# A change to a kernel

A Trainium2 kernel in Tile for eight cores. Each change is traced through the code before it is run; then its result is given, and at the end why.

## The reference

~~~python
import numpy as np
import jax
import jax.numpy as jnp
def _softmax(x, axis=-1):
    return jax.nn.softmax(x, axis=axis)
def _gelu(x):
    return jax.nn.gelu(x, approximate=True)
def _silu(x):
    return jax.nn.silu(x)
def _sigmoid(x):
    return jax.nn.sigmoid(x)
def _layernorm(x, axis=-1, eps=1e-05):
    m = jnp.mean(x, axis=axis, keepdims=True)
    v = jnp.var(x, axis=axis, keepdims=True)
    return (x - m) / jnp.sqrt(v + eps)
def _scatter_add(tgt, idx, src, axis=0):
    return tgt.at[idx].add(src)
def _segment_sum(src, seg, n):
    return jax.ops.segment_sum(src, seg, n)
kernel_name = 'mk_cond_resid_d2_seqx_r4_c0d4d3'
def setup_float32(seed: int=0):
    np.random.seed(seed)
    _w = jnp.asarray
    def _rec_inputs():
        import jax
        import jax.numpy as jnp
        _rk = jax.random.key(0)
        x = -0.0003929 + 0.9999 * jax.random.normal(jax.random.fold_in(_rk, 1), (64, 64, 256), jnp.float32)
        _lenS = 64 - jax.random.randint(jax.random.fold_in(_rk, 7), (64,), 0, max(1, 64 // 4) + 1, jnp.int32)
        _lenS2 = 64 - jax.random.randint(jax.random.fold_in(_rk, 8), (64,), 0, max(1, 64 // 4) + 1, jnp.int32)
        cond_1024 = 0.00782532 + 1.00527 * jax.random.normal(jax.random.fold_in(_rk, 11), (64, 256), jnp.float32)
        return (x, cond_1024)
    x, cond_1024 = _rec_inputs()
    def _L0_cond_setup():
        import jax, jax.numpy as jnp
        import numpy as np
        EPS = 1e-08
        key = jax.random.key(0)
        ks = jax.random.split(key, 8)
        B, S, D, H = (8, 512, 256, 256)
        scale = 1.0 / np.sqrt(D)
        return {'input_seq': jax.random.normal(ks[0], (B, S, D), dtype=jnp.float32), 'initial_hidden': jax.random.normal(ks[1], (B, H), dtype=jnp.float32), 'W_f': jax.random.normal(ks[2], (H, D), dtype=jnp.float32) * scale, 'b_f': jnp.zeros((H,), dtype=jnp.float32), 'W_i': jax.random.normal(ks[3], (H, D), dtype=jnp.float32) * scale, 'b_i': jnp.zeros((H,), dtype=jnp.float32), 'W_h': jax.random.normal(ks[4], (H, D), dtype=jnp.float32) * scale, 'b_h': jnp.zeros((H,), dtype=jnp.float32)}
    _L0_cond_all = _L0_cond_setup()
    _L0_cond_in = {k: v for k, v in _L0_cond_all.items() if k in ('W_f', 'b_f', 'W_i', 'b_i', 'W_h', 'b_h')}
    del _L0_cond_all
    def _L1_cond_setup():
        import jax, jax.numpy as jnp
        import numpy as np
        N, T, D, H = (128, 128, 256, 256)
        key = jax.random.key(0)
        k1, k2, k3, k4 = jax.random.split(key, 4)
        x = jax.random.normal(k1, (N, T, D), dtype=jnp.float32)
        h0 = jax.random.normal(k2, (N, H), dtype=jnp.float32)
        Wx = jax.random.normal(k3, (D, H), dtype=jnp.float32) / np.sqrt(D)
        Wh = jax.random.normal(k4, (H, H), dtype=jnp.float32) / np.sqrt(H)
        b = jnp.zeros((H,), dtype=jnp.float32)
        return {'x': x, 'h0': h0, 'Wx': Wx, 'Wh': Wh, 'b': b}
    _L1_cond_all = _L1_cond_setup()
    _L1_cond_in = {k: v for k, v in _L1_cond_all.items() if k in ('Wx', 'Wh', 'b')}
    del _L1_cond_all
    return {'x': x, 'cond_1024': cond_1024, 'L0_cond_W_f': _L0_cond_in['W_f'], 'L0_cond_b_f': _L0_cond_in['b_f'], 'L0_cond_W_i': _L0_cond_in['W_i'], 'L0_cond_b_i': _L0_cond_in['b_i'], 'L0_cond_W_h': _L0_cond_in['W_h'], 'L0_cond_b_h': _L0_cond_in['b_h'], 'L1_cond_Wx': _L1_cond_in['Wx'], 'L1_cond_Wh': _L1_cond_in['Wh'], 'L1_cond_b': _L1_cond_in['b']}
def reference_float32(x, cond_1024, L0_cond_W_f, L0_cond_b_f, L0_cond_W_i, L0_cond_b_i, L0_cond_W_h, L0_cond_b_h, L1_cond_Wx, L1_cond_Wh, L1_cond_b):
    import jax
    import jax.numpy as jnp
    def _L0_cond_ref(input_seq, initial_hidden, W_f, b_f, W_i, b_i, W_h, b_h):
        import jax, jax.numpy as jnp
        import numpy as np
        EPS = 1e-08
        forget_gate = jax.nn.sigmoid(jnp.einsum('bsd,hd->bsh', input_seq, W_f) + b_f)
        input_gate = jax.nn.sigmoid(jnp.einsum('bsd,hd->bsh', input_seq, W_i) + b_i)
        gate_sum = forget_gate + input_gate + EPS
        forget_norm = forget_gate / gate_sum
        input_norm = input_gate / gate_sum
        candidate = jnp.einsum('bsd,hd->bsh', input_seq, W_h) + b_h
        new_info = input_norm * candidate
        log_ret = jnp.log(forget_norm + EPS)
        log_cumprod = jnp.cumsum(log_ret, axis=1)
        B, _, H = log_cumprod.shape
        padded = jnp.concatenate([jnp.zeros((B, 1, H), dtype=log_cumprod.dtype), log_cumprod], axis=1)
        scaling = jnp.exp(log_cumprod[:, -1:, :] - padded[:, :-1, :])
        hidden = jnp.cumsum(scaling * new_info, axis=1)
        hidden = hidden + jnp.exp(log_cumprod) * initial_hidden[:, None, :]
        return hidden
    def _L1_cond_ref(x, h0, Wx, Wh, b):
        import jax, jax.numpy as jnp
        import numpy as np
        N, T, D, H = (128, 128, 256, 256)
        xp = jnp.einsum('ntd,dh->nth', x, Wx) + b
        def step(prev_h, xp_t):
            next_h = jnp.tanh(xp_t + prev_h @ Wh)
            return (next_h, next_h)
        _, h = jax.lax.scan(step, h0, jnp.swapaxes(xp, 0, 1))
        return jnp.swapaxes(h, 0, 1)
    x = x + _L0_cond_ref(x, cond_1024, L0_cond_W_f, L0_cond_b_f, L0_cond_W_i, L0_cond_b_i, L0_cond_W_h, L0_cond_b_h)
    x = x + _L1_cond_ref(x, cond_1024, L1_cond_Wx, L1_cond_Wh, L1_cond_b)
    return x
_drawn_inputs = setup_float32
def setup_float32(seed=0):
    import zlib
    import numpy as np
    out = dict(_drawn_inputs(seed))
    spreads = {'L0_cond_b_f': (0.0, 0.8),
     'L0_cond_b_i': (0.0, 0.8),
     'L0_cond_b_h': (0.0, 0.8),
     'L1_cond_b': (0.0, 0.1)}
    factors = {}
    for name, (base, spread) in spreads.items():
        noise = np.random.default_rng([zlib.crc32(name.encode()), seed]).standard_normal(out[name].shape)
        drawn = base * np.exp(spread * noise) if base else spread * noise
        out[name] = jnp.asarray(drawn.astype(out[name].dtype))
    for name, factor in factors.items():
        out[name] = (out[name] * factor).astype(out[name].dtype)
    return out
def setup_inputs():
    return {k: jnp.asarray(v).astype(jnp.bfloat16) for k, v in setup_float32(0).items()}
def reference(**inputs):
    out = reference_float32(**{k: v.astype(jnp.float32) for k, v in inputs.items()})
    return jax.tree.map(lambda v: v.astype(jnp.bfloat16), out)
~~~

## The kernel

This version passes the check below.

~~~python
import concourse.bass as bass
import concourse.tile as tile
from concourse import mybir
BF = mybir.dt.bfloat16
F32 = mybir.dt.float32
AF = mybir.ActivationFunctionType
OP = mybir.AluOpType
ET = mybir.EngineType
EPS = 1e-8
EA, EB = 199 / 128 * 2.0 ** -14, 221 / 128 * 2.0 ** -14
B = 8
CHUNKS = [(0, 4), (4, 8), (8, 16), (16, 32), (32, 48), (48, 64)]
OUTS = [(0, 16), (16, 32), (32, 44), (44, 52), (52, 58), (58, 62), (62, 64)]
EARLY = 8
def input_shard_spec():
    c = ("core_a", "core_b", "hbm")
    return {"x": (c, None, None), "cond_1024": (c, None)}
def flat(t):
    return t.rearrange("p a b -> p (a b)")
def kernel(tc, ins, outs):
    nc = tc.nc
    out = outs[0]
    x, cond = ins["x"], ins["cond_1024"]
    groups = [list(range(8))]
    with (
        tc.sbuf_pool(name="sb", bufs=1) as sb,
        tc.psum_pool(name="pxp", bufs=2) as pxp,
        tc.psum_pool(name="pw", bufs=2) as pw,
        tc.psum_pool(name="pc", bufs=1) as pc,
        tc.manual_schedule(engines={ET.PE, ET.Activation, ET.DVE, ET.Pool, ET.SP}),
    ):
        T = lambda shape, dt, name: sb.tile(shape, dt, name=name)
        V, A, G, P = nc.vector, nc.scalar, nc.gpsimd, nc.tensor
        def psx(shape, dt, name, tag):
            return pxp.tile(shape, dt, name=name, tag=tag)
        def mm(o, l, r, start, stop):
            P.matmul(o, l, r, start=start, stop=stop, skip_group_check=True)
        x_n = T([128, 4, 256], BF, "x_n")
        w_n = {g: T([128, 2, 256], BF, "wn_" + g) for g in "fih"}
        wx, wh = T([128, 2, 256], BF, "wx"), T([128, 2, 256], BF, "wh")
        cnd = T([8, 256], BF, "cnd")
        bA, bB = T([128, 128], BF, "bA"), T([128, 128], BF, "bB")
        ident, warm = T([128, 128], BF, "ident"), T([128, 128], BF, "warm")
        tiny = T([128, 1], F32, "tiny")
        ea, eb = T([128, 128], BF, "ea"), T([128, 256], BF, "eb")
        def ldw(eng, dst, name):
            eng.dma_start(out=dst[:], in_=ins[name][:, :].rearrange("(c p) d -> p c d", p=128))
        def ldb(eng, dst, row, name):
            eng.dma_start(out=dst[row:row + 2, :], in_=ins[name][:].rearrange("(c p) -> c p", p=128))
        V.memset(warm[:], 0.0)
        V.memset(bA[:], 0.0)
        V.memset(ident[:], 1.0)
        V.memset(tiny[:], 0.0)
        V.memset(bB[:], 0.0)
        ldb(G, bA, 0, "L0_cond_b_f")
        ldb(G, bA, 2, "L0_cond_b_i")
        G.affine_select(out=ident[:], in_=ident[:], compare_op=OP.is_equal, fill=0.0, base=0,
                        pattern=[[-1, 128]], channel_multiplier=1)
        xr = x[:, :, :].rearrange("b (h q) d -> (b h) q d", q=4)
        ldw(nc.sync, w_n["f"], "L0_cond_W_f")
        ldw(A, w_n["i"], "L0_cond_W_i")
        nc.sync.dma_start(out=x_n[:, 0:2, :], in_=xr[:, 0:2, :])
        nc.sync.dma_start(out=x_n[:, 2:4, :], in_=xr[:, 2:4, :])
        ldw(nc.sync, w_n["h"], "L0_cond_W_h")
        ldw(nc.sync, wx, "L1_cond_Wx")
        ldw(nc.sync, wh, "L1_cond_Wh")
        ldb(nc.sync, bB, 0, "L0_cond_b_h")
        nc.sync.dma_start(out=cnd[:], in_=cond[:, :])
        ldb(G, bB, 2, "L1_cond_b")
        A.activation(tiny[:], tiny[:], AF.Sigmoid)
        V.memset(ea[:], 0.0)
        V.memset(ea[0:1, :], EA)
        V.memset(eb[:], EB)
        gpad, dg, pg = (T([128, 145], F32, n) for n in ("gpad", "dg", "pg"))
        V.memset(gpad[:], 0.0)
        V.memset(dg[:], 0.0)
        V.memset(dg[:, 9::9], 1.0)
        pads = {}
        for key, w in [(min(i, 3), t1 - t0 + 1) for i, (t0, t1) in enumerate(CHUNKS[:4])]:
            eng = V if w < 17 else G
            pads[key] = d = {"dr": T([128, 16 * w + 1], F32, f"dr{key}"), "mk": T([128, 16, w], F32, f"mk{key}"),
                           "df": T([128, 16, w], F32, f"df{key}"),
                           "wp": T([128, 16, w], F32, f"wp{key}")}
            eng.memset(d["dr"][:], 0.0)
            if key == 0:
                eng.memset(d["dr"][:, w::w], 1.0)
            eng.memset(d["mk"][:], 1.0)
            eng.memset(d["mk"][:, :, 0], 0.0)
            eng.memset(d["df"][:], 0.0)
            eng.memset(d["wp"][:, :, 0], 0.0)
        x1 = T([128, 2, 64, 8], BF, "x1")
        xtb = T([128, 2, 64, 8], BF, "xtb")
        H = T([128, 2, 64, 8], BF, "H")
        tails = [T([128, 2, 128], BF, n) for n in ("x1_t", "H_t", "x_t")]
        for t in tails:
            G.memset(t[:], 0.0)
        tail = lambda part: tails[part][:, :, 0:16].rearrange("p c (b u) -> p c b u", u=2)
        def hv(j, t):
            return H[:, j, t, :] if t < 62 else tail(1)[:, j, :, t - 62]
        afs = {}
        for i in (0, 1, 2, 3):
            w = CHUNKS[i][1] - CHUNKS[i][0] + 1
            afs[i] = T([128, 16 * w + 1], F32, f"af{i}")
            G.memset(afs[i][:, 0::w], 0.0)
        wps = psx([128, 128], F32, "wps", "xp0")
        for i in range(18):
            mm(wps[:], warm[:], warm[:], True, True)
        xT = T([128, 4, 2, 128], BF, "xT")
        wT = {}
        xps_ = {}
        def tx(q, eng):
            ps = psx([128, 2, 128], BF, "xT_ps", "xp0" if q == 3 else "xp1")
            for dc in range(2):
                P.transpose(ps[:, dc, :], x_n[:, q, dc * 128:(dc + 1) * 128], ident[:])
            xps_[q] = ps
            if eng is A:
                A.copy(xT[:, q], ps[:])
            elif eng is V:
                V.tensor_copy(xT[:, q], ps[:])
        def tw(g, eng):
            ps = psx([128, 2, 256], BF, "wT_ps", "xp0")
            for hc in range(2):
                for dc in range(2):
                    P.transpose(ps[:, dc, hc * 128:(hc + 1) * 128], w_n[g][:, hc, dc * 128:(dc + 1) * 128], ident[:])
            wT[g] = T([128, 2, 256], BF, "wT_" + g)
            if eng is A:
                A.copy(wT[g][:], ps[:])
            else:
                eng.tensor_copy(wT[g][:], ps[:])
        def rows(g, n, rep):
            return ident[:, g:g + n].unsqueeze(2).to_broadcast([128, n, rep])
        s_all, n_all = T([128, 4, 256], F32, "s_all"), T([128, 4, 256], F32, "n_all")
        sg = T([128, 4, 512], BF, "sg")
        m2, n2 = T([128, 2, 256], F32, "m2"), T([128, 2, 256], F32, "n2")
        m4, n4 = T([128, 16, 16], F32, "m4"), T([128, 16, 16], F32, "n4")
        gp, sp = {}, {}
        cps = pc.tile([128, 4, 2, 128], F32, name="cps")
        bcol = T([128, 4], F32, "bcol")
        gp = {}
        def g_bias(q, g):
            pool, tag = (pxp, f"xp{g}") if q % 2 else (pw, "w")
            gp[q, g] = pool.tile([128, 2, 128], F32, name="gps", tag=tag)
            if (q, g) != (1, 0):
                mm(gp[q, g][:], bA[:], rows(2 * g, 2, 128), True, False)
        def gate(q, g):
            if (q, g) not in gp:
                g_bias(q, g)
            ps = gp[q, g]
            own = (q, g) == (1, 0)
            for hc in range(2):
                for dc in range(2):
                    mm(ps[:, hc, :], wT["fi"[g]][:, dc, hc * 128:(hc + 1) * 128], xT[:, q, dc, :], own and dc == 0, dc == 1)
            o = sg[:, q, g * 256:(g + 1) * 256]
            if own:
                for hc in range(2):
                    A.activation(o[:, hc * 128:(hc + 1) * 128], ps[:, hc, :], AF.Sigmoid, bias=bcol[:, hc:hc + 1])
            else:
                A.activation(o, flat(ps[:]), AF.Sigmoid)
        def fi(q):
            return sg[:, q, 0:256], sg[:, q, 256:512]
        def s_(q):
            fg, ig = fi(q)
            V.scalar_tensor_tensor(s_all[:, q], ig, EPS, fg, OP.add, OP.add)
        def s_pe(q):
            sp[q] = pw.tile([128, 256], F32, name="sps", tag="w")
            for l, r, a, z in ((ea[:], eb[:], True, False), (ident[:], fi(q)[0], False, False), (ident[:], fi(q)[1], False, True)):
                mm(sv(q), l, r, a, z)
        def sv(q):
            return s_all[:, q] if q < 2 else sp[q][:]
        def n_(q):
            V.scalar_tensor_tensor(n_all[:, q], sv(q), EPS, fi(q)[0], OP.mult, OP.add)
        def mul(eng, o, a, b):
            eng.tensor_tensor(o, a, b, OP.mult)
        wT["h"] = T([128, 2, 256], BF, "wT_h")
        def twh(hc, eng):
            ps = psx([128, 2, 128], BF, "wT_ps", "xp0")
            for dc in range(2):
                P.transpose(ps[:, dc, :], w_n["h"][:, hc, dc * 128:(dc + 1) * 128], ident[:])
            if eng is not None:
                eng.copy(wT["h"][:, :, hc * 128:(hc + 1) * 128], ps[:])
            return ps
        tw("f", V)
        tw("i", V)
        tx(0, A)
        tx(1, A)
        g_bias(0, 0)
        g_bias(0, 1)
        mm(cps[:, 0, 0, 0:4], bA[:], ident[:, 0:4], True, True)
        V.tensor_copy(bcol[:], cps[:, 0, 0, 0:4])
        es = T([128, 256], F32, "es")
        gate(0, 0)
        gate(0, 1)
        tx(2, V)
        gate(1, 0)
        s_(0)
        G.tensor_scalar(es[:], s_all[:, 0], EPS, 0.0, OP.mult, OP.add)
        G.tensor_tensor(n_all[:, 0], es[:], fi(0)[0], OP.add)
        gate(1, 1)
        tx(3, V)
        s_(1)
        for q in (2, 3):
            for g in range(2):
                gate(q, g)
        wh_ps = [twh(0, None), None]
        def whc(hc, eng):
            (A.copy if eng is A else V.tensor_copy)(wT["h"][:, :, hc * 128:(hc + 1) * 128], wh_ps[hc][:])
        n_(1)
        mul(V, m2[:, 0], s_all[:, 0], s_all[:, 1])
        mul(G, n2[:, 0], n_all[:, 0], n_all[:, 1])
        s_pe(2)
        h0_ps = psx([128, 2, 8], BF, "h0_ps", "xp1")
        for c in range(2):
            P.transpose(h0_ps[:, c, :], cnd[:, c * 128:(c + 1) * 128], ident[0:8, 0:8])
        h0 = T([128, 2, 8], BF, "h0")
        wh_ps[1] = twh(1, None)
        s_pe(3)
        sh = psx([128, 4, 16], F32, "sh", "xp1")
        mm(sh[:], ea[:], eb[:, 0:64].rearrange("p (q s) -> p q s", q=4), True, False)
        for g in range(2):
            mm(sh[:], ident[:], sg[:, :, g * 256:(g + 1) * 256].rearrange("p q (s h) -> p q s h", h=16)[:, :, :, 0], False, g == 1)
        lr = T([128, 4, 16, EARLY], F32, "lr")
        rr = {i: T([128, 4, 16, n], F32, f"rr{i}") for i, n in ((1, 1), (2, 2), (3, 4))}
        lr0, r0 = T([128, 4, 16], F32, "lr0"), T([128, 4, 16], F32, "r0")
        lm, g4 = T([128, 16, 16], F32, "lm"), T([128, 16, 16], F32, "g4")
        G.memset(g4[:, :, 0], 1.0)
        whc(0, V)
        mul(V, m2[:, 1], m2[:, 0], sv(2))
        n_(2)
        mul(G, n2[:, 1], n2[:, 0], n_all[:, 2])
        mul(V, flat(m4[:]), m2[:, 1], sv(3))
        n_(3)
        V.memset(lr[:, 0, 0, 1:2], 0.0)
        V.tensor_copy(h0[:], h0_ps[:])
        G.tensor_copy(pads[0]["df"][:, :, 0], flat(h0[:]))
        whc(1, V)
        A.preload_act_table_set("natural_log_exp_and_others")
        A.activation(lr0[:], sh[:], AF.Ln)
        A.activation(lm[:, :, 1:], m4[:, :, 1:], AF.Ln)
        A.activation(r0[:], lr0[:], AF.Exp, scale=-1.0)
        A.activation(m4[:, :, 1:], lm[:, :, 1:], AF.Exp, scale=-1.0)
        A.activation(lr[:, 0:2, :, 1:], s_all[:, 0:2].rearrange("p q (s h) -> p q s h", h=16)[:, :, :, 1:EARLY], AF.Ln)
        for q in (2, 3):
            A.activation(lr[:, q, :, 1:], sv(q).rearrange("p (s h) -> p s h", h=16)[:, :, 1:EARLY], AF.Ln)
        def exps(i, a, b):
            o = CHUNKS[i][0] // 4
            A.activation(rr[i][:, :, :, a - o:b - o], lr[:, :, :, a:b], AF.Exp, scale=-1.0)
        exps(1, 1, 2)
        A.preload_act_table_set("exp_and_others")
        for qq in (0, 2):
            mm(cps[:, qq:qq + 2].rearrange("p q c t -> p c q t"), bB[:], ident[:, 0:2].unsqueeze(2).unsqueeze(3).to_broadcast([128, 2, 2, 128]), True, False)
        for hc in range(2):
            for qq in (0, 2):
                for dc in range(2):
                    mm(cps[:, qq:qq + 2, hc, :], wT["h"][:, dc, hc * 128:(hc + 1) * 128], xT[:, qq:qq + 2, dc, :], False, dc == 1)
        def tv(t, h0_, h1_):
            return t.rearrange("p q (s h) -> p s h q", h=16)[:, :, h0_:h1_, :]
        xTs = xT[:].rearrange("p q c t -> p q (c t)")
        cpv = cps[:].rearrange("p q c t -> p q (c t)")
        x1v = x1[:, :, 0:64, :].rearrange("p c t b -> p c b t")
        pgv = pg[:, 1:145].rearrange("p (s e) -> p s e", e=9)
        PGI = {4: 0, 8: 1, 16: 2, 24: 3, 32: 4, 40: 5, 48: 6, 56: 7, 64: 8}
        st = {"c": flat(h0[:]), "s": None}
        CH = [{} for _ in CHUNKS]
        def q4(t):
            return t.rearrange("p s (h q) -> p s h q", q=4)
        def recip(i):
            t0, t1 = CHUNKS[i]
            a, b = t0 // 4, t1 // 4
            if b > EARLY:
                r = T([128, 16, t1 - t0], F32, f"r{i}")
                V.reciprocal(q4(r[:]), tv(s_all[:], a, b))
                CH[i]["r"] = q4(r[:])
            else:
                CH[i]["r"] = rr[i][:].rearrange("p q s h -> p s h q")
        def afv(i):
            t0, t1 = CHUNKS[i]
            n, a, b = t1 - t0, t0 // 4, t1 // 4
            w = n + 1
            d = CH[i]
            d["af"] = afs.get(i) or T([128, 16 * w + 1], F32, f"af{i}")
            d["v"] = T([128, 16, n], F32, f"v{i}")
            if i > 3:
                G.memset(d["af"][:, 0::w], 0.0)
            af4 = d["af"][:, 0:16 * w].rearrange("p (s w) -> p s w", w=w)[:, :, 1:]
            G.tensor_tensor(q4(af4), tv(n_all[:], a, b), d["r"], OP.mult)
            if i == 1:
                dr(1, G)
            G.tensor_tensor(q4(d["v"][:]), tv(sg[:, :, 256:512], a, b), d["r"], OP.mult)
        def geo(i):
            t0, t1 = CHUNKS[i]
            return CH[i], pads[min(i, 3)], t1 - t0, t0 // 4, t1 // 4, t1 - t0 + 1
        def df(i):
            d, c, n, a, b, w = geo(i)
            V.tensor_copy(c["df"][:, :, 0], flat(h0[:]) if i == 0 else CH[i - 1]["ch"][:, :, CHUNKS[i - 1][1] - CHUNKS[i - 1][0]])
        def dr(i, eng):
            d, c, n, a, b, w = geo(i)
            eng.tensor_copy(c["dr"][:, w::w], pgv[:, :, PGI[CHUNKS[i][1]]])
        def wpp(i):
            d, c, n, a, b, w = geo(i)
            (A.copy if i == 2 else V.tensor_copy)(c["wp"][:, :, 0], CH[i - 1]["cw"][:, :, CHUNKS[i - 1][1] - CHUNKS[i - 1][0]])
        def chs(i):
            d, c, n, a, b, w = geo(i)
            d["ch"] = T([128, 16, w], BF if i in (1, 2) else F32, f"ch{i}")
            with nc.allow_low_precision(reason="matmul operand; the scan's state is float32"):
                V.tensor_tensor_scan(flat(d["ch"][:]), d["af"][:, 0:16 * w], flat(c["df"][:]), 0.0, OP.mult, OP.add)
        def vc(i):
            d, c, n, a, b, w = geo(i)
            V.tensor_tensor(q4(d["v"][:]), q4(d["v"][:]), tv(cpv, a, b), OP.mult)
        def pks(i):
            d, c, n, a, b, w = geo(i)
            d["pk"] = T([128, 16 * w + 1], F32, f"pk{i}")
            V.tensor_tensor_scan(d["pk"][:, 16 * w:0:-1], d["af"][:, 16 * w:0:-1], c["dr"][:, 16 * w:0:-1], 0.0, OP.mult, OP.add)
        def wp(i):
            d, c, n, a, b, w = geo(i)
            V.tensor_tensor(c["wp"][:, :, 1:], d["v"][:], d["pk"][:, 0:16 * w].rearrange("p (s w) -> p s w", w=w)[:, :, 1:], OP.mult)
        def cws(i):
            d, c, n, a, b, w = geo(i)
            d["cw"] = T([128, 16, w], BF if i in (1, 2) else F32, f"cw{i}")
            with nc.allow_low_precision(reason="matmul operand; the scan's state is float32"):
                V.tensor_tensor_scan(flat(d["cw"][:]), flat(c["mk"][:]), flat(c["wp"][:]), 0.0, OP.mult, OP.add)
        def x1s(i, eng=V):
            d, c, n, a, b, w = geo(i)
            t0, t1 = CHUNKS[i]
            hv = lambda t: t[:, :, 1:].rearrange("p (c b) t -> p c b t", b=8)
            eng.tensor_tensor(x1v[:, :, :, t0:t1], hv(d["cw"]), hv(d["ch"]), OP.add)
        d0 = CH[0]
        d0["af"], d0["v"] = afs[0], T([128, 16, 4], F32, "v0")
        r0v = r0[:].rearrange("p q s -> p s q")
        yq, yr, chb = T([128, 16, 1], BF, "yq"), T([128, 16, 3], BF, "yr"), T([128, 16, 5], BF, "chb")
        mul(V, flat(n4[:]), n2[:, 1], n_all[:, 3])
        V.tensor_copy(tiny[:], m4[:, 0, 1:2])
        gp9 = gpad[:, 0:144].rearrange("p (s e) -> p s e", e=9)
        mul(G, afs[0][:, 0:80].rearrange("p (s w) -> p s w", w=5)[:, :, 1:], n_all[:].rearrange("p q (s h) -> p s q h", h=16)[:, :, :, 0], r0v)
        mul(G, d0["v"][:], sg[:, :, 256:512].rearrange("p q (s h) -> p s q h", h=16)[:, :, :, 0], r0v)
        mul(V, g4[:, :, 1:], n4[:, :, 1:], m4[:, :, 1:])
        af0 = afs[0][:, 0:80].rearrange("p (s w) -> p s w", w=5)
        pks(0)
        vc(0)
        mul(V, gp9[:, :, 1:], g4[:, :, 0::2], g4[:, :, 1::2])
        wp(0)
        V.tensor_tensor_scan(pg[:, 144:0:-1], gpad[:, 144:0:-1], dg[:, 144:0:-1], 0.0, OP.mult, OP.add)
        pg4 = pgv[:, :, 0:1].to_broadcast([128, 16, 4])
        c0 = T([128, 16], BF, "c0")
        mul(V, c0[:], af0[:, :, 1], pads[0]["df"][:, :, 0])
        mul(V, yq[:, :, 0], pads[0]["wp"][:, :, 1], pgv[:, :, 0])
        mul(V, yr[:], pads[0]["wp"][:, :, 2:], pg4[:, :, 1:])
        with nc.allow_low_precision(reason="matmul operand; the scan's state is float32"):
            V.tensor_tensor_scan(flat(chb[:]), afs[0][:, 0:80], flat(pads[0]["df"][:]), 0.0, OP.mult, OP.add)
        d0["ch"] = chb
        recip(1)
        afv(1)
        for i in (2, 3):
            dr(i, G)
        pks(1)
        df(1)
        cws(0)
        vc(1)
        def rest(i):
            if i > 3:
                recip(i)
                afv(i)
                dr(i, G)
            if i > 1:
                pks(i)
                vc(i)
            if i > 1:
                wpp(i)
            chs(i)
            if i == 1:
                mul(V, pads[1]["wp"][:, :, 0], d0["cw"][:, :, 4], pgv[:, :, 0])
            wp(i)
            if i + 1 < len(CHUNKS):
                df(i + 1)
            cws(i)
            x1s(i)
        xps = {}
        def xp_bias(i, j):
            t0, t1 = CHUNKS[i]
            xps[i, j] = psx([128, t1 - t0, 8], F32, f"xp{j}", f"xp{j}")
            mm(flat(xps[i, j][:]), bB[:], ident[:, 2 + j:3 + j].to_broadcast([128, (t1 - t0) * 8]), True, False)
        def xp_part(i, j, k, part):
            mm(xps[i, j][:], wx[:, k, j * 128:(j + 1) * 128], CH[i][part][:, k * 8:(k + 1) * 8, 1:].rearrange("p b t -> p t b"), False, False)
        def xp_mm(i, j, k):
            t0, t1 = CHUNKS[i]
            mm(flat(xps[i, j][:]), wx[:, k, j * 128:(j + 1) * 128], flat(x1[:, k, t0:t1, :]), False, False)
        prev = [h0[:, 0, :], h0[:, 1, :]]
        fill = {}
        def at(t, f, *a):
            fill.setdefault(t, []).append(lambda: f(*a))
        def xtv(k, a, b):
            return xT[:, :, k, :].rearrange("p q (b h) -> p h q b", h=16)[:, a:b]
        def xp_x(i, j, k):
            t0, t1 = CHUNKS[i]
            mm(xps[i, j][:].rearrange("p (h q) b -> p h q b", q=4), wx[:, k, j * 128:(j + 1) * 128], xtv(k, t0 // 4, t1 // 4), False, False)
        for i, (t0, t1) in enumerate(CHUNKS[1:], 1):
            far, near = {1: ((1, 1, 2), (3, 3)), 2: ((5, 5, 6), (7, 7)), 3: ((8, 9, 10), (14, 15)), 4: ((20, 21, 22), (30, 31))}.get(
                i, ((t0 - 12, t0 - 11, t0 - 10), (t0 - 3, t0 - 2)))
            at(far[0], xp_bias, i, 0)
            at(far[0], xp_bias, i, 1)
            for j in range(2):
                for k in range(2):
                    at(far[1 + j], xp_x, i, j, k)
            for j in range(2):
                for k in range(2):
                    if i < 3:
                        at(t0 - 2, xp_part, i, j, k, "ch")
                        at(t0 - 1, xp_part, i, j, k, "cw")
                    else:
                        at(near[j], xp_mm, i, j, k)
        JK = [(j, k) for j in range(2) for k in range(2)]
        def wxs(j, k):
            return wx[:, k, j * 128:(j + 1) * 128]
        def xc(i, j, t):
            if i:
                return xps[i, j][:, t - CHUNKS[i][0], :]
            return xq[0, j][:, 0, :] if t == 0 else xq[1, j][:, t - 1, :]
        def step(i, t):
            for n, (j, k) in enumerate(JK):
                for k3 in {(2, 1): (0,), (3, 1): (1,), (3, 2): (0, 1)}.get((t, n), ()):
                    y_mm(3, j, k3)
                mm(xc(i, j, t), wh[:, k, j * 128:(j + 1) * 128], prev[k], False, False)
        xq = {}
        for m, (a, b) in enumerate(((0, 1), (1, 4))):
            for j in range(2):
                xq[m, j] = psx([128, b - a, 8], F32, f"xq{j}", f"xp{j}")
                mm(flat(xq[m, j][:]), bB[:], ident[:, 2 + j:3 + j].to_broadcast([128, (b - a) * 8]), True, False)
                for k in range(2):
                    mm(xq[m, j][:], wxs(j, k), xT[:, a:b, k, :].rearrange("p q (b h) -> p h q b", h=16)[:, 0], False, False)
            if m == 0:
                step(0, 0)
        for src in (c0[:], yq[:, :, 0]):
            for j, k in JK:
                mm(xq[0, j][:, 0, :], wxs(j, k), src[:, k * 8:(k + 1) * 8], False, False)
        def y_mm(u, j, k):
            a = max(u - 1, 0)
            src = yq[:, :, 0] if u == 0 else yr[:, :, u - 1]
            mm(xq[1, j][:, a:, :], wxs(j, k), src[:, k * 8:(k + 1) * 8].unsqueeze(1).to_broadcast([128, 3 - a, 8]), False, False)
        for u in range(3):
            for j, k in JK:
                y_mm(u, j, k)
        for j, k in JK:
            mm(xq[1, j][:], wxs(j, k), chb[:, k * 8:(k + 1) * 8, 2:].rearrange("p b t -> p t b"), False, False)
        at(0, exps, 2, 2, 4)
        at(0, recip, 2)
        at(0, afv, 2)
        at(1, exps, 3, 4, 6)
        at(2, exps, 3, 6, 8)
        evs = [T([64, u1 - u0, 256] if u1 < 64 else [32, 2 * (u1 - u0), 256], BF, f"ev{i}") for i, (u0, u1) in enumerate(OUTS)]
        cctx = tc.collective(replica_groups=groups, shared_outs=[e[:] for e in evs], sems=len(OUTS))
        ops = {}
        def out_mm(i, c, part):
            u0, u1 = OUTS[i]
            if i not in ops:
                ops[i] = pw.tile([128, 256], F32, name="op", tag="w")
            if part == 2:
                src = xtb
            else:
                src = (x1, H)[part]
            v0 = max(u1 - 16, 0)
            l = flat(src[:, c, v0:v0 + 16, :]) if u1 < 64 else tails[part][:, c]
            mm(ops[i][:, c * 128:(c + 1) * 128], l, ident[:], part == 2 and c == 0, part == 1)
        def send(i):
            u0, u1 = OUTS[i]
            m = (u1 - u0) * 8
            o = 0 if u1 == 64 or u0 == 0 else 128 - m
            mine = T([128, 256], BF, f"mine{i}")
            if u1 == 64:
                A.copy(mine[o:o + m, :], ops[i][o:o + m, :])
            else:
                V.tensor_copy(mine[:], ops[i][:])
            pat, sizes = ("R (t b) f -> S (R b) t f", {"b": 8}) if u1 < 64 else ("R (b w) f -> S (R b) w f", {"b": 4})
            inc = cc.remote_dma_broadcast_einops(evs[i][:], mine[o:o + m, :], remote_sem=cc.sems[i], repeat=pat, sizes=sizes)
            cc.wait_inc(cc.sems[i], inc, acquire=[evs[i][:]])
            dst = out[:, u0:u1, :]
            nc.sync.dma_start(out=dst if u1 < 64 else dst.rearrange("(p e) t f -> p e t f", e=2), in_=evs[i][:] if u1 < 64 else evs[i][:].rearrange("p (e t) f -> p e t f", e=2))
        for i, (u0, u1) in enumerate(OUTS):
            px, p1, u1 = {16: (16, 17, 18), 32: (32, 33, 34), 64: (61, 63, 64)}.get(u1, (u1 - 3, u1 - 2, u1))
            for c in range(2):
                at(px, out_mm, i, c, 2)
                at(p1, out_mm, i, c, 0)
                at(u1, out_mm, i, c, 1)
            at(u1, send, i)
        cc = None
        for i, (t0, t1) in enumerate(CHUNKS):
            if i + 1 < len(CHUNKS):
                if i == 2:
                    recip(3)
                    afv(3)
                    for q in range(4):
                        G.tensor_copy(xtb[:, :, q:64:4, :], xT[:, q].rearrange("p c (b h) -> p c h b", h=16))
                    mul(G, d0["cw"][:, :, 1:], d0["cw"][:, :, 1:], pg4)
                    x1s(0, G)
                    for c in range(2):
                        G.tensor_copy(tail(2)[:, c], xtb[:, c, 62:64, :].rearrange("p u b -> p b u"))
                rest(i + 1)
                if i == 4:
                    for c in range(2):
                        G.tensor_copy(tail(0)[:, c], x1[:, c, 62:64, :].rearrange("p u b -> p b u"))
                if i == 2:
                    for q in (2, 3):
                        V.tensor_copy(s_all[:, q], sv(q))
            if i == 2:
                cc = cctx.__enter__()
            for t in range(t0, t1):
                if t:
                    step(i, t)
                for j in range(2):
                    A.activation(hv(j, t), xc(i, j, t), AF.Tanh)
                prev = [hv(0, t), hv(1, t)]
                for f in fill.get(t, ()):
                    f()
        for f in fill[64]:
            f()
        cctx.__exit__(None, None, None)
~~~

## The check

Each version is built for the chip and then run in the instruction-level simulator with its race detector on. The run must end, and the outputs must be finite and agree with the reference within bounds. A version can fail by a data race, a semaphore race, a deadlock, NaN or inf, wrong values, a read of memory that it has not written, or a refusal by the build. The simulator fills memory that was never written with NaN and refuses most reads of bytes that still belong to an earlier tile. Tile gives a tile its slot at its first write; tiles of one tag take their slots in the order in which the code first writes them, while other ready work may be reordered; a deadlock over slots is found when the kernel is built.

## Change 1, to the kernel above

~~~diff
--- before.py
+++ after.py
@@ -33,7 +33,12 @@
         V, A, G, P = nc.vector, nc.scalar, nc.gpsimd, nc.tensor
         def psx(shape, dt, name, tag):
             return pxp.tile(shape, dt, name=name, tag=tag)
+        cols = [0]
         def mm(o, l, r, start, stop):
+            n = 1
+            for d in r.shape[1:]:
+                n *= d
+            cols[0] += n
             P.matmul(o, l, r, start=start, stop=stop, skip_group_check=True)
         x_n = T([128, 4, 256], BF, "x_n")
         w_n = {g: T([128, 2, 256], BF, "wn_" + g) for g in "fih"}
@@ -373,16 +378,19 @@
                 df(i + 1)
             cws(i)
             x1s(i)
-        xps = {}
+        xps, spare = {}, {}
         def xp_bias(i, j):
             t0, t1 = CHUNKS[i]
-            xps[i, j] = psx([128, t1 - t0, 8], F32, f"xp{j}", f"xp{j}")
-            mm(flat(xps[i, j][:]), bB[:], ident[:, 2 + j:3 + j].to_broadcast([128, (t1 - t0) * 8]), True, False)
+            full = psx([128, 512], F32, f"xp{j}", f"xp{j}")
+            xps[i, j] = full[:, 0:(t1 - t0) * 8].rearrange("p (t b) -> p t b", b=8)
+            if j == 0:
+                spare[i] = full[:, 128:512]
+            mm(flat(xps[i, j]), bB[:], ident[:, 2 + j:3 + j].to_broadcast([128, (t1 - t0) * 8]), True, False)
         def xp_part(i, j, k, part):
             mm(xps[i, j][:], wx[:, k, j * 128:(j + 1) * 128], CH[i][part][:, k * 8:(k + 1) * 8, 1:].rearrange("p b t -> p t b"), False, False)
         def xp_mm(i, j, k):
             t0, t1 = CHUNKS[i]
-            mm(flat(xps[i, j][:]), wx[:, k, j * 128:(j + 1) * 128], flat(x1[:, k, t0:t1, :]), False, False)
+            mm(flat(xps[i, j]), wx[:, k, j * 128:(j + 1) * 128], flat(x1[:, k, t0:t1, :]), False, False)
         prev = [h0[:, 0, :], h0[:, 1, :]]
         fill = {}
         def at(t, f, *a):
@@ -393,7 +401,7 @@
             t0, t1 = CHUNKS[i]
             mm(xps[i, j][:].rearrange("p (h q) b -> p h q b", q=4), wx[:, k, j * 128:(j + 1) * 128], xtv(k, t0 // 4, t1 // 4), False, False)
         for i, (t0, t1) in enumerate(CHUNKS[1:], 1):
-            far, near = {1: ((1, 1, 2), (3, 3)), 2: ((5, 5, 6), (7, 7)), 3: ((8, 9, 10), (14, 15)), 4: ((20, 21, 22), (30, 31))}.get(
+            far, near = {1: ((1, 1, 2), (3, 3)), 2: ((4, 5, 6), (7, 7)), 3: ((8, 9, 10), (14, 15)), 4: ((16, 20, 21), (30, 31)), 5: ((32, 36, 37), (45, 46))}.get(
                 i, ((t0 - 12, t0 - 11, t0 - 10), (t0 - 3, t0 - 2)))
             at(far[0], xp_bias, i, 0)
             at(far[0], xp_bias, i, 1)
@@ -474,12 +482,21 @@
             dst = out[:, u0:u1, :]
             nc.sync.dma_start(out=dst if u1 < 64 else dst.rearrange("(p e) t f -> p e t f", e=2), in_=evs[i][:] if u1 < 64 else evs[i][:].rearrange("p (e t) f -> p e t f", e=2))
         for i, (u0, u1) in enumerate(OUTS):
-            px, p1, u1 = {16: (16, 17, 18), 32: (32, 33, 34), 64: (61, 63, 64)}.get(u1, (u1 - 3, u1 - 2, u1))
+            px, p1, u1 = {16: (17, 18, 19), 32: (33, 34, 35), 64: (61, 63, 64)}.get(u1, (u1 - 3, u1 - 2, u1))
             for c in range(2):
                 at(px, out_mm, i, c, 2)
                 at(p1, out_mm, i, c, 0)
                 at(u1, out_mm, i, c, 1)
             at(u1, send, i)
+        def keep_warm(i, t, done):
+            n = min((512 if t < 8 else 448) - done, 384)
+            if t in (0, 3, 7) or t > 61 or n < 64:
+                return
+            if i + 1 < len(CHUNKS):
+                mm(spare[i + 1][:, 0:n], warm[:], wide[:, 0:n], True, True)
+            else:
+                mm(cps[:, 0:2].rearrange("p q c t -> p (q c t)")[:, 0:n], warm[:], wide[:, 0:n], True, True)
+        wide = xT[:].rearrange("p q c t -> p (q c t)")
         cc = None
         for i, (t0, t1) in enumerate(CHUNKS):
             if i + 1 < len(CHUNKS):
@@ -507,8 +524,10 @@
                 for j in range(2):
                     A.activation(hv(j, t), xc(i, j, t), AF.Tanh)
                 prev = [hv(0, t), hv(1, t)]
+                c0 = cols[0]
                 for f in fill.get(t, ()):
                     f()
+                keep_warm(i, t, cols[0] - c0)
         for f in fill[64]:
             f()
         cctx.__exit__(None, None, None)
~~~

### Trace

1. The diff, hunk by hunk.
- `cols` and `mm`: counts the columns of every moving operand in Python. No instruction changes.
- `xp_bias`: the tile becomes `full`, `[128, 512]` F32, under tags `xp0`/`xp1` (2 slots each). `xps[i, j]` becomes a view of its first `(t1-t0)*8` columns, and `spare[i]` is columns 128:512 of the j = 0 tile.
- `xp_mm`: drops one `[:]`.
- `far`: the bias of chunk 2 moves from t = 5 to 4, of chunk 4 from 20 to 16, of chunk 5 to 32. The x parts and `near` of chunk 5 shift, and chunk 4's x parts move too.
- `OUTS`: the first two sends move one step later.
- `keep_warm`: a matmul of `warm` by `wide` (`xT`) into `spare[i + 1]`, or into `cps` in the last chunk, with start and stop True.
- Main loop: `c0` becomes an int, and `keep_warm` runs after each step's fills.

2. Names and Python.
Does `c0 = cols[0]` destroy the tile `c0`? The tile is read by `for src in (c0[:], yq[:, :, 0])`, which is executed before the main loop, and no later closure reads it. `wide` is bound before the first call. `xps[i, j]` is now a view, and `xps[i, j][:]`, `flat(...)` and `[:, t - CHUNKS[i][0], :]` still give shapes `[128, n, 8]`, `[128, n*8]` and `[128, 8]`. This closes.

3. Space and operands.
A `[128, 512]` F32 tile is 2048 bytes, exactly one bank; PSUM tiles were already padded to a bank, so nothing grows. The widest chunk is 16 steps, 128 columns, so `spare` does not overlap the view. `n` is at most 384, equal to 512 - 128. The moving operand is bf16 in SBUF with 384 columns, `warm` is 128 × 128 bf16, and the output is PSUM, all legal for TensorE. `warm` is memset to zero; all four q of `xT` are written by `tx` before the loop. The product is finite zeros.

4. Is `spare[i + 1]` bound at each call?
Chunk 0: t = 0 is skipped, and at t = 1 the fill runs `xp_bias(1, 0)` before `keep_warm`. Chunk 1 at t = 4: `xp_bias(2, 0)` is now in fill 4. Chunk 2 at t = 8, chunk 3 at 16, chunk 4 at 32: each bias is in that step's fill. Chunk 5 takes `cps`. Every lookup finds its key.

5. Do earlier biases deadlock over slots?
Tag `xp0` order is xq[0,0] (slot A), xq[1,0] (B), chunk 1 (A), chunk 2 (B), chunk 3 (A), and so on. Chunk 2's first write follows step 4 on PE, which needs the tanh of t = 3, the last read of xq[1,0]. Chunk 4 at t = 16 reuses chunk 2's slot, last read by the tanh of t = 15, on which step 16 depends. Chunk 5 at t = 32 needs chunk 3's slot, last read at t = 31. No cycle. Tag `w`: output 0 is used at 17 to 19, output 1 at 33 to 35, output 2 from 41. They remain in order.

6. Bank conflicts.
While chunk i runs, ScalarE reads the bank of chunk i and the warm matmul writes that of chunk i + 1, a different tile. In chunk 5 the target is `cps`, whose last reader is `vc(5)`, emitted in `rest(5)` before chunk 4's steps; Tile orders that write after the read. Nothing here is unordered.

7. What does the warm matmul do to the written-bits of the bank it shares?
`mm(spare[i + 1][:, 0:n], warm[:], wide[:, 0:n], True, True)` has start True. The Trainium skill's PSUM page states that a `first_mm` matmul clears the bits over the whole 2 KiB bank on the quadrants it writes, whichever bytes it targets, and that a later matmul without `first_mm` overwrites where the bit is clear. The output spans 128 partitions, so all four quadrants are cleared. `xps[i + 1, 0]` lies in that bank in columns 0 upward, and its group is still open. The passing code leans on this same rule in `out_mm`, where only c = 0 starts the bank.

8. Chunk 1 by hand, j = 0.
t = 1: the biases have 32 columns each, the two `xp_x` 32 each, done = 128, n = min(512 - 128, 384) = 384, so the matmul is issued. Bias and x parts stay as data but their bits clear. t = 2: `xp_part(1, 0, 0, "ch")` with start False finds clear bits and overwrites all 32 columns; bias and x part are lost. The k = 1 part adds. Done is six matmuls of 32, 192, n = 320: the bits clear again. t = 3: the `cw` parts overwrite the `ch` sum. `keep_warm` is skipped at 3, so step 4 adds to a pre-activation holding only the `cw` part.

9. Chunk 3, a middle trip.
t = 14: `xp_mm(3, 0, k)` twice, 128 columns each, done = 256, n = min(448 - 256, 384) = 192: issued, clearing the bits. t = 15: the j = 1 pair, n = 192, issued again into the j = 0 bank. At t = 16 `step(3, 16)` issues `mm(xc(3, 0, 16), wh[...], prev[0], False, False)`: the bit is clear, so it overwrites the whole input projection of that column, and k = 1 adds. Later columns of chunk 3 are clear likewise, since chunk 3's warm matmuls go to chunk 4's bank. Half of the hidden units become tanh of the recurrent term alone.

10. Last trip: chunk 5's j = 0 matmuls sit at t = 45. At 46 the j = 1 pair leaves n = 192, and at 47 the fill is small, so the bits clear before step 48 too. In chunk 5 itself the `cps` target harms no live data.

11. Could it become NaN? Every overwritten value is a finite product and Tanh bounds the result to ±1. The outputs stay finite, while the missing input projection is of order one, feeding both later steps and outputs.

12. Weighing: names, slots, bounds, operand legality and ordering close. The start flag in a shared bank is certain on every schedule, since PE order fixes it and no check on the group is active (`skip_group_check=True`). The forecast is finite, wrong outputs from t = 4 onward.

Verdict before the run: it gives wrong values (chance of passing: 3 in 100).

### Result

The version gave wrong values.

~~~text
AssertionError: relative error 4.213710e-01 > 2e-2
assert 0.4213709781229441 < 0.02
~~~

## Trying a fix

Steps 7 and 8 found it: start True in `mm(spare[i + 1][:, 0:n], warm[:], wide[:, 0:n], True, True)` clears the bits of the open group in `xps[i + 1, 0]`. The relative error 4.213710e-01 against the bound 2e-2 is that lost input projection, with finite outputs.

~~~diff
--- before.py
+++ after.py
@@ -494,5 +494,5 @@
                 return
             if i + 1 < len(CHUNKS):
-                mm(spare[i + 1][:, 0:n], warm[:], wide[:, 0:n], True, True)
+                mm(spare[i + 1][:, 0:n], warm[:], wide[:, 0:n], False, False)
             else:
                 mm(cps[:, 0:2].rearrange("p q c t -> p (q c t)")[:, 0:n], warm[:], wide[:, 0:n], True, True)
~~~

The j = 0 bias alone now starts each shared bank, on PE before any warm matmul there. A warm matmul without start overwrites spare columns whose bits are clear and adds finite zeros elsewhere; columns 0 to 127 stay untouched. The `cps` branch may keep its start, since `vc(5)` was the last reader. No tile or slot changes. The remaining risk is a second fault hidden by the wrong values, perhaps in the moved biases or outputs, though the trace closes those. Chance of passing: 93 in 100.

The patched version passed the check.

The pass bears out the cause: one start flag was enough. The patch cures the fault, adds no order, and gives up nothing of the change: the warm matmuls, spare columns, moved biases and shifted sends all stay. `cps` needs no mending, since nothing reads it after `vc(5)`. The moved biases and sends were run only together with the rest, so neither is proven alone; the patched version was not run on a chip.

## Why change 1 failed

The Trainium skill's PSUM page decides the case: a start clears the written-bits of the whole 2 KiB bank on the quadrants it writes, and a later matmul without it overwrites where a bit is clear. Before the change each `xps` tile had its bank to itself, and only its own bias started it. A chip would be harmed too: the page measures this overwriting on trn2, with no error raised.

The trace in hindsight. The forecast was right. Step 7 decided it, asking what a start in `spare` does to the open sum in the same bank; steps 8 to 10 traced that. One remark in step 1 is false: `near` of chunk 5 does not shift, since the default `(t0 - 3, t0 - 2)` was already (45, 46); only its bias and x parts move, and nothing rests on it. The column counts of steps 8 to 10 hold on a recount; the fill at t = 47 is empty, so n = 384 there. The finite failure agrees with step 11. The patched version keeps the tiles, views and early biases of steps 2 to 5, and its run raised no objection to them.

To carry over. When a dummy matmul is placed in unused columns of a PSUM bank that holds an open accumulation, check its start flag: on trn2 a start clears the written-bits of the whole bank on the quadrants written, even if the columns are disjoint.
